# A change to a kernel

A Trainium2 kernel in raw Bass. Each change is traced through the code before it is run; then its result is given, and at the end why.

## The inputs

The reference program's inputs, by name, type and shape:

~~~text
x: float32 [32, 56, 512]
ctx_4096: float32 [32, 1500, 512]
L0_xattn_Wq: float32 [512, 512]
L0_xattn_bq: float32 [512]
L0_xattn_Wk: float32 [512, 512]
L0_xattn_bk: float32 [512]
L0_ffn_sign: float32 [512, 512]
L0_ffn_scale: float32 []
~~~

## The kernel

This version passes the check below.

~~~python
from contextlib import ExitStack
import concourse.bass as bass
from concourse import mybir
F32 = mybir.dt.float32
F32R = mybir.dt.float32r
ALU = mybir.AluOpType
ACT = mybir.ActivationFunctionType
AX_X = mybir.AxisListType.X
HALF = 64
QUAD = 32
QUADS = 4
GROUPS = 3
SLOTS = 8
LOW = -1e30
def xattn_ffn_kernel(nc, x, ctx_in, Wq, bq, Wk, bk, sign, scale, out):
    B, T, D = x.shape
    S = ctx_in.shape[1]
    STEPS = B // 2
    C = D // 128
    J = D // QUAD
    KT_N = 12
    Q = S // KT_N
    KPG = KT_N // GROUPS
    GK = KPG * Q
    R = HALF + T
    SCALE = float(D) ** -0.5
    EPS = 1e-5
    MAIN = Q // 16 * 16
    REST = Q - (QUADS - 1) * QUAD
    GAPS = QUAD - REST
    assert Q * KT_N == S and 96 < Q < 128 and T <= HALF and STEPS % 2 == 0 and J == 2 * SLOTS
    x_v = x.rearrange("(n b) t d -> n b t d", b=2)
    out_v = out.rearrange("(n b) t d -> n b t d", b=2)
    ctx_rows = ctx_in.rearrange("b s d -> (b s) d")
    with ExitStack() as stack:
        def sb(name, shape):
            return stack.enter_context(nc.sbuf_tensor(name, shape, F32))
        def sb_r(name, shape):
            return stack.enter_context(nc.sbuf_tensor(name, shape, F32R))
        def pb(name, shape):
            return stack.enter_context(nc.psum_tensor(name, shape, F32))
        def sem(name):
            return stack.enter_context(nc.semaphore(name))
        keys = [sb(f"keys{i}", [128, 2, KT_N, D]) for i in range(2)]
        turned = sb("turned", [128, SLOTS, 2, KT_N, QUAD])
        wk = keys[1][:, 0, 0:C, :]
        wq = keys[1][:, 1, 0:C, :]
        signs = keys[1][:, 0, KPG:KPG + C, :]
        wqk = sb("wqk", [128, C, D])
        qbias = sb("qbias", [128, C])
        crep = sb("crep", [128, D])
        cconst = sb("cconst", [128, 1])
        bqc = sb("bqc", [128, C])
        bkc = sb("bkc", [128, C])
        bprod = sb("bprod", [128, C])
        bsum = sb("bsum", [128, 1])
        signs_high = sb_r("signs_high", [128, C, D])
        signs_low = sb_r("signs_low", [128, C, D])
        gain_in = sb("gain_in", [1, 1])
        gain = sb("gain", [128, 1])
        gabs = sb("gabs", [128, 1])
        gexp = sb("gexp", [128, 1])
        glog = sb("glog", [128, 1])
        softplus = sb("softplus", [128, 1])
        ones = sb("ones", [128, 128])
        ident = sb("ident", [128, 128])
        minus_half = sb("minus_half", [128, 1])
        eps = sb("eps", [128, 1])
        x_norm = sb("x_norm", [128, D])
        x_res = sb("x_res", [128, D])
        xn = sb("xn", [128, D])
        xnT = sb("xnT", [128, C, 128])
        cprod = sb("cprod", [128, D])
        crow = [sb(f"crow{i}", [128, 1]) for i in range(2)]
        qT = sb("qT", [128, QUADS, C, 2, T])
        gmax = sb("gmax", [128, QUADS])
        smax = sb("smax", [128, 1])
        cmax = sb("cmax", [128, 1])
        ebias = sb("ebias", [128, 1])
        gsum = sb("gsum", [128, GROUPS])
        rsum = sb("rsum", [128, 1])
        rinv = sb("rinv", [128, 1])
        probs = sb("probs", [128, KT_N, 128])
        bkrep = probs[:, 0:C, :]
        probsT = sb("probsT", [128, KT_N, R])
        x1 = sb("x1", [128, D])
        x1n = sb("x1n", [128, D])
        x1nT_high = sb_r("x1nT_high", [128, C, R])
        x1nT_low = sb_r("x1nT_low", [128, C, R])
        result = sb("result", [128, D])
        xstat = sb("xstat", [128, 6])
        xmv = sb("xmv", [128, 2])
        xvar = sb("xvar", [128, 1])
        xrstd = sb("xrstd", [128, 1])
        ystat = sb("ystat", [128, 6])
        ymv = sb("ymv", [128, 2])
        yvar = sb("yvar", [128, 1])
        yrstd = sb("yrstd", [128, 1])
        scores = pb("scores", [128, QUADS, 512])
        bank_a = pb("bank_a", [128, 512])
        bank_b = pb("bank_b", [128, 512])
        bank_c = pb("bank_c", [128, 512])
        attended = pb("attended", [128, 512])
        wk_loaded = sem("wk_loaded")
        wq_loaded = sem("wq_loaded")
        b_loaded = sem("b_loaded")
        sign_loaded = sem("sign_loaded")
        gain_loaded = sem("gain_loaded")
        keys_loaded = [sem(f"keys_loaded{i}") for i in range(2)]
        x_norm_loaded = sem("x_norm_loaded")
        x_res_loaded = sem("x_res_loaded")
        out_stored = sem("out_stored")
        consts_ready = sem("consts_ready")
        ident_zero = sem("ident_zero")
        x_zeroed = sem("x_zeroed")
        bprod_ready = sem("bprod_ready")
        bsum_ready = sem("bsum_ready")
        brep_ready = sem("brep_ready")
        setup_small = sem("setup_small")
        smalls_copied = sem("smalls_copied")
        setup_mm = sem("setup_mm")
        wqk_act = sem("wqk_act")
        wqk_dve = sem("wqk_dve")
        psum_zeroed = sem("psum_zeroed")
        psum_set = sem("psum_set")
        gain_copied = sem("gain_copied")
        gabs_ready = sem("gabs_ready")
        gexp_ready = sem("gexp_ready")
        glog_ready = sem("glog_ready")
        softplus_ready = sem("softplus_ready")
        signs_high_ready = sem("signs_high_ready")
        signs_split = sem("signs_split")
        turned_ready = sem("turned_ready")
        turned_used = sem("turned_used")
        xstat_ready = sem("xstat_ready")
        xmv_ready = sem("xmv_ready")
        xvar_ready = sem("xvar_ready")
        xrstd_ready = sem("xrstd_ready")
        xn_ready = sem("xn_ready")
        crow_ready = sem("crow_ready")
        xT_full = sem("xT_full")
        xT_copied = sem("xT_copied")
        q_full = sem("q_full")
        q_copied = sem("q_copied")
        q_spread_act = sem("q_spread_act")
        q_spread_dve = sem("q_spread_dve")
        gmax_ready = sem("gmax_ready")
        smax_ready = sem("smax_ready")
        cmax_ready = sem("cmax_ready")
        ebias_ready = sem("ebias_ready")
        exp_ready = sem("exp_ready")
        rsum_ready = sem("rsum_ready")
        rinv_ready = sem("rinv_ready")
        probsT_full = sem("probsT_full")
        probsT_copied = sem("probsT_copied")
        attended_group = sem("attended_group")
        x1_ready = sem("x1_ready")
        ystat_ready = sem("ystat_ready")
        ymv_ready = sem("ymv_ready")
        yvar_ready = sem("yvar_ready")
        yrstd_ready = sem("yrstd_ready")
        x1n_ready = sem("x1n_ready")
        yT_full = sem("yT_full")
        y_high_ready = sem("y_high_ready")
        y_low_ready = sem("y_low_ready")
        ffn_full = sem("ffn_full")
        result_ready = sem("result_ready")
        block = stack.enter_context(nc.Block())
        def over_steps(engine, step):
            step(0, 0, 0)
            with engine.Fori(0, STEPS // 2 - 2) as i:
                step(i * 2 + 1, 1, i)
                step(i * 2 + 2, 0, i + 1)
            step(STEPS - 3, 1, STEPS // 2 - 2)
            step(STEPS - 2, 0, STEPS // 2 - 1)
            step(STEPS - 1, 1, STEPS // 2 - 1)
        def is_first(p):
            return isinstance(p, int) and p == 0
        def is_last(p, back=0):
            return isinstance(p, int) and p >= STEPS - 1 - back
        @block.sync
        def _(sp):
            def load_keys(p, par, g):
                for b in range(2):
                    dst = keys[par][:, b, KPG * g:KPG * (g + 1), :].rearrange("q k d -> q (k d)")
                    at = p * (2 * S) + (b * S + g * GK)
                    if is_last(p) and b == 1 and g == GROUPS - 1:
                        src = ctx_rows[at:at + GK, :].rearrange("(q k) d -> q (k d)", k=KPG)
                        sp.dma_start(dst[0:MAIN], src[0:MAIN]).then_inc(keys_loaded[par], 16)
                        sp.dma_start(dst[MAIN:Q], src[MAIN:Q]).then_inc(keys_loaded[par], 16)
                    else:
                        src = ctx_rows[bass.ds(at, 128 * KPG), :].rearrange("(q k) d -> q (k d)", k=KPG)
                        sp.dma_start(dst, src).then_inc(keys_loaded[par], 16)
            def load_x(p, dst, loaded):
                src = x_v[bass.ds(p, 1)].rearrange("n b t d -> (n b) t d")
                for b in range(2):
                    sp.dma_start(dst[b * HALF:b * HALF + T, :], src[b]).then_inc(loaded, 16)
            def store(p):
                dst = out_v[bass.ds(p, 1)].rearrange("n b t d -> (n b) t d")
                for b in range(2):
                    sp.dma_start(dst[b], result[b * HALF:b * HALF + T, :]).then_inc(out_stored, 16)
            sp.dma_start(wk, Wk.rearrange("(p c) x -> p c x", c=C)).then_inc(wk_loaded, 16)
            sp.dma_start(bqc[:], bq.rearrange("(p c) -> p c", c=C)).then_inc(b_loaded, 16)
            sp.dma_start(bkc[:], bk.rearrange("(p c) -> p c", c=C)).then_inc(b_loaded, 16)
            sp.dma_start(wq, Wq.rearrange("(p c) x -> p c x", c=C)).then_inc(wq_loaded, 16)
            sp.dma_start(gain_in[:], scale.rearrange("(a b) -> a b", a=1)).then_inc(gain_loaded, 16)
            sp.wait_ge(x_zeroed, 2)
            load_x(0, x_norm, x_norm_loaded)
            load_x(0, x_res, x_res_loaded)
            for g in range(GROUPS):
                load_keys(0, 0, g)
            sp.dma_start(signs, sign.rearrange("(c p) o -> p c o", p=128)).then_inc(sign_loaded, 16)
            sp.wait_ge(xn_ready, 1)
            load_x(1, x_norm, x_norm_loaded)
            sp.wait_ge(setup_mm, C)
            sp.wait_ge(signs_split, 1)
            for g in range(GROUPS):
                load_keys(1, 1, g)
            def step(p, par, half):
                if not is_first(p):
                    sp.wait_ge(x1_ready, p)
                    load_x(p, x_res, x_res_loaded)
                if not is_last(p, 1):
                    sp.wait_ge(xn_ready, p + 2)
                    load_x(p + 2, x_norm, x_norm_loaded)
                if not is_first(p):
                    sp.wait_ge(result_ready, p)
                    store(p - 1)
                if not is_last(p, 1):
                    for g in range(GROUPS):
                        sp.wait_ge(attended_group, p * GROUPS + g + 1)
                        load_keys(p + 2, par, g)
            over_steps(sp, step)
            sp.wait_ge(result_ready, STEPS)
            store(STEPS - 1)
            sp.wait_ge(out_stored, 32 * STEPS)
        @block.gpsimd
        def _(pool):
            nc.gpsimd.memset(ones[:], 1.0).then_inc(consts_ready, 1)
            nc.gpsimd.memset(x_norm[:], 0.0).then_inc(x_zeroed, 1)
            nc.gpsimd.memset(x_res[:], 0.0).then_inc(x_zeroed, 1)
            nc.gpsimd.memset(ident[:], 0.0).then_inc(ident_zero, 1)
            nc.gpsimd.memset(minus_half[:], -0.5).then_inc(consts_ready, 1)
            nc.gpsimd.memset(eps[:], EPS).then_inc(consts_ready, 1)
            pool.wait_ge(ident_zero, 1)
            nc.gpsimd.affine_select(out=ident[:], in_=ident[:], compare_op=ALU.not_equal, fill=1.0, base=0,
                                    pattern=[[-1, 128]], channel_multiplier=1).then_inc(consts_ready, 1)
            pool.wait_ge(consts_ready, 3)
            def x_rstd(p):
                pool.wait_ge(xmv_ready, p + 1)
                nc.gpsimd.tensor_tensor(xvar[0:R, :], xmv[0:R, 1:2], eps[0:R, :], ALU.add).then_inc(xvar_ready, 1)
                pool.wait_ge(xvar_ready, p + 1)
                nc.gpsimd.tensor_tensor(xrstd[0:R, :], xvar[0:R, :], minus_half[0:R, :],
                                        ALU.pow).then_inc(xrstd_ready, 1)
            def y_rstd(p):
                pool.wait_ge(ymv_ready, p + 1)
                nc.gpsimd.tensor_tensor(yvar[0:R, :], ymv[0:R, 1:2], eps[0:R, :], ALU.add).then_inc(yvar_ready, 1)
                pool.wait_ge(yvar_ready, p + 1)
                nc.gpsimd.tensor_tensor(yrstd[0:R, :], yvar[0:R, :], minus_half[0:R, :],
                                        ALU.pow).then_inc(yrstd_ready, 1)
            x_rstd(0)
            x_rstd(1)
            def step(p, par, half):
                if not is_first(p):
                    y_rstd(p - 1)
                if not is_last(p, 1):
                    x_rstd(p + 2)
            over_steps(pool, step)
            y_rstd(STEPS - 1)
        @block.scalar
        def _(act):
            def copy(out_ap, in_ap):
                return nc.scalar.activation(out_ap, in_ap, ACT.Copy)
            def x_copy(p):
                act.wait_ge(xT_full, p + 1)
                copy(xnT[:, :, 0:R], bank_a[:, 0:C * R].rearrange("p (c r) -> p c r", c=C)).then_inc(xT_copied, 1)
            def q_spread(p):
                act.wait_ge(q_copied, p + 1)
                for i in range(QUADS):
                    f = (i + 1) % QUADS
                    copy(qT[QUAD * i:QUAD * (i + 1), 1, :, :, :],
                         qT[QUAD * f:QUAD * (f + 1), 0, :, :, :]).then_inc(q_spread_act, 1)
            def exps(p):
                act.wait_ge(ebias_ready, p + 1)
                for g in range(GROUPS):
                    nc.scalar.activation(
                        probs[0:R, KPG * g:KPG * (g + 1), :].rearrange("r k (i c) -> r i k c", c=QUAD),
                        scores[0:R, :, KPG * QUAD * g:KPG * QUAD * (g + 1)].rearrange("r i (k c) -> r i k c", c=QUAD),
                        ACT.Exp, bias=ebias[0:R, :], scale=1.0, accum_out=gsum[0:R, g:g + 1]).then_inc(exp_ready, 1)
            def probs_copy(p, g):
                bank = (bank_c, bank_a, bank_b)[g]
                act.wait_ge(probsT_full, p * GROUPS + g + 1)
                copy(probsT[0:Q, KPG * g:KPG * (g + 1), :],
                     bank[0:Q, 0:KPG * R].rearrange("q (k r) -> q k r", r=R)).then_inc(probsT_copied, 1)
            def y_high(p):
                act.wait_ge(yT_full, p + 1)
                copy(x1nT_high[:, :, :],
                     bank_b[:, 0:C * R].rearrange("p (c r) -> p c r", c=C)).then_inc(y_high_ready, 1)
            act.wait_ge(gabs_ready, 1)
            nc.scalar.activation(gexp[:], gabs[:], ACT.Exp, scale=-1.0).then_inc(gexp_ready, 1)
            act.wait_ge(gexp_ready, 1)
            nc.scalar.activation(glog[:], gexp[:], ACT.Ln, bias=1.0).then_inc(glog_ready, 1)
            for xc in (0, 2):
                act.wait_ge(setup_mm, xc + 1)
                nc.scalar.activation(wqk[:, xc, :], scores[:, xc, :], ACT.Copy, scale=SCALE).then_inc(wqk_act, 1)
            x_copy(0)
            act.wait_ge(sign_loaded, 16)
            copy(signs_high[:, :, :], signs).then_inc(signs_high_ready, 1)
            q_spread(0)
            def step(p, par, half):
                if not is_last(p):
                    x_copy(p + 1)
                if not is_first(p):
                    y_high(p - 1)
                exps(p)
                if not is_last(p):
                    q_spread(p + 1)
                for g in range(GROUPS):
                    probs_copy(p, g)
            over_steps(act, step)
            y_high(STEPS - 1)
        @block.vector
        def _(dve):
            def turn(p, par, half, j):
                if not (is_first(p) and j < SLOTS):
                    dve.wait_ge(turned_used, p * J + (j - SLOTS + 1))
                nc.vector.transpose(
                    turned[:, j % SLOTS, :, :, :].rearrange("p b k c -> p (b k) c"),
                    keys[par][:, :, :, QUAD * j:QUAD * (j + 1)].rearrange("p b k c -> p (b k) c")
                ).then_inc(turned_ready, 1)
            def turns(p, par, half, js):
                if js[0] == 0:
                    dve.wait_ge(keys_loaded[par], half * 96 + 96 + (16 if is_last(p) else 0))
                for j in js:
                    turn(p, par, half, j)
            def x_stats(p):
                dve.wait_ge(x_norm_loaded, p * 32 + 32)
                nc.vector.bn_stats(xstat[0:R, :], x_norm[0:R, :]).then_inc(xstat_ready, 1)
            def x_aggregate(p):
                nc.vector.bn_aggr(xmv[0:R, :], xstat[0:R, :]).then_inc(xmv_ready, 1)
            def x_normalise(p):
                dve.wait_ge(xrstd_ready, p + 1)
                if not is_first(p):
                    dve.wait_ge(xT_full, p)
                nc.vector.tensor_scalar(xn[0:R, :], x_norm[0:R, :], xmv[0:R, 0:1], xrstd[0:R, :],
                                        ALU.subtract, ALU.mult).then_inc(xn_ready, 1)
            def c_column(p, par):
                dve.wait_ge(xn_ready, p + 1)
                nc.vector.tensor_tensor_reduce(out=cprod[0:R, :], in0=xn[0:R, :], in1=crep[0:R, :], scale=1.0,
                                               scalar=cconst[0:R, :], op0=ALU.mult, op1=ALU.add,
                                               accum_out=crow[par][0:R, :]).then_inc(crow_ready, 1)
            def q_add(p):
                dve.wait_ge(q_full, p + 1)
                nc.vector.tensor_tensor(qT[:, 0, :, :, :].rearrange("p c b t -> p c (b t)"),
                                        bank_c[:, 0:C * 2 * T].rearrange("p (c n) -> p c n", c=C),
                                        qbias[:, :].rearrange("p (c o) -> p c o", o=1).to_broadcast([128, C, 2 * T]),
                                        ALU.add).then_inc(q_copied, 1)
            def q_spread(p):
                dve.wait_ge(q_copied, p + 1)
                for i in (0, 2):
                    f = (i + 2) % QUADS
                    nc.vector.tensor_copy(qT[QUAD * i:QUAD * (i + 2), 2, :, :, :],
                                          qT[QUAD * f:QUAD * (f + 2), 0, :, :, :]).then_inc(q_spread_dve, 1)
                for i in range(QUADS):
                    f = (i + 3) % QUADS
                    nc.vector.tensor_copy(qT[QUAD * i:QUAD * (i + 1), 3, :, :, :],
                                          qT[QUAD * f:QUAD * (f + 1), 0, :, :, :]).then_inc(q_spread_dve, 1)
            def softmax_bias(p, par):
                dve.wait_ge(turned_used, p * J + J)
                nc.vector.reduce_max(gmax[0:R, :], scores[0:R, :, 0:KT_N * QUAD], AX_X).then_inc(gmax_ready, 1)
                dve.wait_ge(gmax_ready, p + 1)
                nc.vector.reduce_max(smax[0:R, :], gmax[0:R, :], AX_X).then_inc(smax_ready, 1)
                dve.wait_ge(smax_ready, p + 1)
                dve.wait_ge(crow_ready, p + 1)
                nc.vector.tensor_tensor(cmax[0:R, :], smax[0:R, :], crow[par][0:R, :], ALU.add).then_inc(cmax_ready, 1)
                dve.wait_ge(cmax_ready, p + 1)
                nc.vector.tensor_tensor(ebias[0:R, :], crow[par][0:R, :], cmax[0:R, :],
                                        ALU.subtract).then_inc(ebias_ready, 1)
            def row_sums(p):
                dve.wait_ge(exp_ready, (p + 1) * GROUPS)
                nc.vector.reduce_sum(rsum[0:R, :], gsum[0:R, :], AX_X).then_inc(rsum_ready, 1)
                dve.wait_ge(rsum_ready, p + 1)
                nc.vector.reciprocal(rinv[0:R, :], rsum[0:R, :]).then_inc(rinv_ready, 1)
            def residual(p):
                dve.wait_ge(attended_group, p * GROUPS + GROUPS)
                dve.wait_ge(rinv_ready, p + 1)
                dve.wait_ge(x_res_loaded, p * 32 + 32)
                nc.vector.scalar_tensor_tensor(out=x1[0:R, :], in0=attended[0:R, :], scalar=rinv[0:R, :],
                                               in1=x_res[0:R, :], op0=ALU.mult, op1=ALU.add).then_inc(x1_ready, 1)
            def x1_stats(p):
                dve.wait_ge(x1_ready, p + 1)
                nc.vector.bn_stats(ystat[0:R, :], x1[0:R, :]).then_inc(ystat_ready, 1)
            def x1_aggregate(p):
                nc.vector.bn_aggr(ymv[0:R, :], ystat[0:R, :]).then_inc(ymv_ready, 1)
            def x1_normalise(p):
                dve.wait_ge(yrstd_ready, p + 1)
                if not is_first(p):
                    dve.wait_ge(yT_full, p)
                nc.vector.tensor_scalar(x1n[0:R, :], x1[0:R, :], ymv[0:R, 0:1], yrstd[0:R, :],
                                        ALU.subtract, ALU.mult).then_inc(x1n_ready, 1)
            def y_low(p):
                dve.wait_ge(y_high_ready, p + 1)
                nc.vector.tensor_tensor(x1nT_low[:, :, :], bank_b[:, 0:C * R].rearrange("p (c r) -> p c r", c=C),
                                        x1nT_high[:, :, :].bitcast(F32), ALU.subtract).then_inc(y_low_ready, 1)
            def finish(p):
                dve.wait_ge(ffn_full, p + 1)
                if not is_first(p):
                    dve.wait_ge(out_stored, p * 32)
                nc.vector.scalar_tensor_tensor(out=result[0:R, :], in0=bank_a[0:R, :], scalar=softplus[0:R, :],
                                               in1=x1[0:R, :], op0=ALU.mult, op1=ALU.add).then_inc(result_ready, 1)
            dve.wait_ge(b_loaded, 32)
            nc.vector.tensor_tensor(bprod[:], bqc[:], bkc[:], ALU.mult).then_inc(bprod_ready, 1)
            dve.wait_ge(consts_ready, 4)
            for dc in range(C):
                nc.vector.tensor_scalar(bkrep[:, dc, :], ones[:], bkc[:, dc:dc + 1], None,
                                        ALU.mult).then_inc(brep_ready, 1)
            dve.wait_ge(bprod_ready, 1)
            nc.vector.reduce_sum(bsum[:], bprod[:], AX_X).then_inc(bsum_ready, 1)
            x_stats(0)
            dve.wait_ge(xstat_ready, 1)
            x_aggregate(0)
            x_normalise(0)
            dve.wait_ge(setup_small, 1)
            nc.vector.tensor_scalar(qbias[:], attended[:, 2:2 + C], SCALE, None, ALU.mult).then_inc(smalls_copied, 1)
            nc.vector.tensor_scalar(crep[:], bank_c[:, :], SCALE, None, ALU.mult).then_inc(smalls_copied, 1)
            nc.vector.tensor_scalar(cconst[:], attended[:, 0:1], SCALE, None, ALU.mult).then_inc(smalls_copied, 1)
            nc.vector.tensor_copy(gain[:], attended[:, 1:2]).then_inc(gain_copied, 1)
            dve.wait_ge(gain_copied, 1)
            nc.vector.scalar_tensor_tensor(out=gabs[:], in0=gain[:], scalar=-1.0, in1=gain[:],
                                           op0=ALU.mult, op1=ALU.max).then_inc(gabs_ready, 1)
            dve.wait_ge(smalls_copied, 3)
            c_column(0, 0)
            nc.vector.memset(attended[:, :], 0.0).then_inc(psum_zeroed, 1)
            for xc in (1, 3):
                dve.wait_ge(setup_mm, xc + 1)
                nc.vector.tensor_scalar(wqk[:, xc, :], scores[:, xc, :], SCALE, None, ALU.mult).then_inc(wqk_dve, 1)
            dve.wait_ge(glog_ready, 1)
            nc.vector.scalar_tensor_tensor(out=softplus[:], in0=gain[:], scalar=0.0, in1=glog[:],
                                           op0=ALU.max, op1=ALU.add).then_inc(softplus_ready, 1)
            dve.wait_ge(wqk_act, 2)
            dve.wait_ge(wqk_dve, 2)
            nc.vector.memset(scores[:, :, :], 0.0).then_inc(psum_zeroed, 1)
            dve.wait_ge(psum_zeroed, 2)
            nc.vector.memset(
                scores[:, QUADS - 1, 0:KT_N * QUAD].rearrange("p (k c) -> p k c", c=QUAD)[:, :, REST:QUAD],
                LOW).then_inc(psum_set, 1)
            x_stats(1)
            dve.wait_ge(xstat_ready, 2)
            x_aggregate(1)
            q_add(0)
            q_spread(0)
            x_normalise(1)
            c_column(1, 1)
            dve.wait_ge(signs_high_ready, 1)
            nc.vector.tensor_tensor(signs_low[:, :, :], signs, signs_high[:, :, :].bitcast(F32),
                                    ALU.subtract).then_inc(signs_split, 1)
            dve.wait_ge(softplus_ready, 1)
            turns(0, 0, 0, range(0, SLOTS))
            def step(p, par, half):
                first, last = is_first(p), is_last(p)
                turns(p, par, half, (SLOTS, SLOTS + 1))
                if not first:
                    residual(p - 1)
                turns(p, par, half, (SLOTS + 2,))
                if not first:
                    x1_stats(p - 1)
                    dve.wait_ge(ystat_ready, p)
                turns(p, par, half, (SLOTS + 3,))
                if not first:
                    x1_aggregate(p - 1)
                turns(p, par, half, (SLOTS + 4, SLOTS + 5))
                if not first:
                    x1_normalise(p - 1)
                turns(p, par, half, (SLOTS + 6, SLOTS + 7))
                softmax_bias(p, par)
                if not first:
                    y_low(p - 1)
                if not last:
                    q_add(p + 1)
                    q_spread(p + 1)
                if not first:
                    finish(p - 1)
                row_sums(p)
                nxt = (p + 1, 1 - par, half + par)
                if not last:
                    turns(*nxt, (0, 1))
                if not is_last(p, 1):
                    x_stats(p + 2)
                    dve.wait_ge(xstat_ready, p + 3)
                if not last:
                    turns(*nxt, (2,))
                if not is_last(p, 1):
                    x_aggregate(p + 2)
                if not last:
                    turns(*nxt, (3, 4))
                if not is_last(p, 1):
                    x_normalise(p + 2)
                if not last:
                    turns(*nxt, (5,))
                if not is_last(p, 1):
                    c_column(p + 2, par)
                if not last:
                    turns(*nxt, (6, 7))
            over_steps(dve, step)
            p = STEPS - 1
            residual(p)
            x1_stats(p)
            dve.wait_ge(ystat_ready, p + 1)
            x1_aggregate(p)
            x1_normalise(p)
            y_low(p)
            finish(p)
        @block.tensor
        def _(pe):
            def transpose_x(p):
                pe.wait_ge(xn_ready, p + 1)
                for c in range(C):
                    mm = pe.transpose(bank_a[:, c * R:(c + 1) * R], xn[0:R, c * 128:(c + 1) * 128], ident[0:R, 0:R])
                mm.then_inc(xT_full, 1)
            def transpose_y(p):
                pe.wait_ge(x1n_ready, p + 1)
                for c in range(C):
                    mm = pe.transpose(bank_b[:, c * R:(c + 1) * R], x1n[0:R, c * 128:(c + 1) * 128], ident[0:R, 0:R])
                mm.then_inc(yT_full, 1)
            xnT_b = xnT[:, :, :].rearrange("p c (b h) -> p c b h", b=2)
            def queries(p):
                pe.wait_ge(xT_copied, p + 1)
                for yc in range(C):
                    for xc in range(C):
                        mm = pe.matmul(bank_c[:, yc * 2 * T:(yc + 1) * 2 * T], wqk[:, xc, yc * 128:(yc + 1) * 128],
                                       xnT_b[:, xc, :, 0:T], start=(xc == 0), stop=(xc == C - 1))
                mm.then_inc(q_full, 1)
            def transpose_probs(p):
                for g in range(GROUPS):
                    bank = (bank_c, bank_a, bank_b)[g]
                    pe.wait_ge(exp_ready, p * GROUPS + g + 1)
                    if g == 0 and not is_last(p):
                        pe.wait_ge(q_copied, p + 2)
                    if g == 1 and not is_first(p):
                        pe.wait_ge(result_ready, p)
                    for k in range(KPG):
                        mm = pe.transpose(bank[0:Q, k * R:(k + 1) * R], probs[0:R, KPG * g + k, 0:Q], ident[0:R, 0:R])
                    mm.then_inc(probsT_full, 1)
            def attend(p, par):
                if not is_first(p):
                    pe.wait_ge(x1_ready, p)
                for g in range(GROUPS):
                    pe.wait_ge(probsT_copied, p * GROUPS + g + 1)
                    for k in range(KPG * g, KPG * (g + 1)):
                        for b in range(2):
                            mm = pe.matmul(attended[b * HALF:b * HALF + T, :], probsT[0:Q, k, b * HALF:b * HALF + T],
                                           keys[par][0:Q, b, k, :], start=(k == 0), stop=(k == KT_N - 1))
                    mm.then_inc(attended_group, 1)
            def score(p):
                pe.wait_ge(q_spread_act, p * QUADS + QUADS)
                pe.wait_ge(q_spread_dve, p * 6 + 6)
                if not is_first(p):
                    pe.wait_ge(exp_ready, p * GROUPS)
                for j in range(J):
                    pe.wait_ge(turned_ready, p * J + j + 1)
                    for i in range(QUADS):
                        n = REST if i == QUADS - 1 else QUAD
                        rows = slice(QUAD * i, QUAD * (i + 1))
                        columns = scores[:, i, 0:KT_N * QUAD].rearrange("p (k c) -> p k c", c=QUAD)
                        for b in range(2):
                            mm = pe.matmul(columns[b * HALF:b * HALF + T, :, 0:n],
                                           qT[rows, (j - i) % QUADS, j // QUADS, b, :],
                                           turned[rows, j % SLOTS, b, :, 0:n], start=(j == 0), stop=(j == J - 1))
                    mm.then_inc(turned_used, 1)
            def feed_forward(p):
                pe.wait_ge(y_high_ready, p + 1)
                if is_first(p):
                    pe.wait_ge(signs_split, 1)
                for c in range(C):
                    pe.matmul(bank_a[0:R, :], x1nT_high[:, c, :], signs_high[:, c, :], start=(c == 0), stop=False)
                    pe.matmul(bank_a[0:R, :], x1nT_high[:, c, :], signs_low[:, c, :], start=False, stop=False)
                pe.wait_ge(y_low_ready, p + 1)
                for c in range(C):
                    mm = pe.matmul(bank_a[0:R, :], x1nT_low[:, c, :], signs_high[:, c, :], start=False,
                                   stop=(c == C - 1))
                mm.then_inc(ffn_full, 1)
            def keep_warm(bank, times):
                for _ in range(times):
                    pe.matmul(bank[:, 0:128], ones[:, :], ones[:, :], start=True, stop=True)
            pe.wait_ge(consts_ready, 1)
            keep_warm(bank_a, 12)
            pe.wait_ge(b_loaded, 32)
            pe.wait_ge(brep_ready, C)
            pe.wait_ge(wk_loaded, 16)
            for yc in range(C):
                for dc in range(C):
                    pe.matmul(attended[:, 2 + yc:3 + yc], wk[:, dc, yc * 128:(yc + 1) * 128], bqc[:, dc:dc + 1],
                              start=(dc == 0), stop=(dc == C - 1))
            pe.wait_ge(wq_loaded, 16)
            for dc in range(C):
                pe.matmul(bank_c[:, :], bkrep[:, dc, :], wq[:, dc, :], start=(dc == 0), stop=(dc == C - 1))
            pe.wait_ge(consts_ready, 4)
            pe.wait_ge(bsum_ready, 1)
            pe.matmul(attended[:, 0:1], ones[:, :], bsum[:, :], start=True, stop=True)
            pe.wait_ge(gain_loaded, 16)
            pe.matmul(attended[:, 1:2], ones[0:1, :], gain_in[:, :], start=True, stop=True).then_inc(setup_small, 1)
            for xc in range(C):
                for dc in range(C):
                    mm = pe.matmul(scores[:, xc, :], wq[:, dc, xc * 128:(xc + 1) * 128], wk[:, dc, :],
                                   start=(dc == 0), stop=(dc == C - 1))
                mm.then_inc(setup_mm, 1)
            transpose_x(0)
            pe.wait_ge(wqk_act, 2)
            pe.wait_ge(wqk_dve, 2)
            pe.wait_ge(smalls_copied, 3)
            queries(0)
            pe.wait_ge(psum_zeroed, 2)
            pe.wait_ge(psum_set, 1)
            def step(p, par, half):
                first, last = is_first(p), is_last(p)
                score(p)
                if not last:
                    transpose_x(p + 1)
                if not first:
                    transpose_y(p - 1)
                if not last:
                    queries(p + 1)
                if not first:
                    feed_forward(p - 1)
                transpose_probs(p)
                attend(p, par)
            over_steps(pe, step)
            p = STEPS - 1
            keep_warm(scores[:, 0, :], 13)
            transpose_y(p)
            feed_forward(p)
_INS = ["x", "ctx_4096", "L0_xattn_Wq", "L0_xattn_bq", "L0_xattn_Wk", "L0_xattn_bk", "L0_ffn_sign", "L0_ffn_scale"]
def kernel(**inputs):
    import numpy as _np
    import concourse.bacc as _bacc
    from concourse import mybir as _mybir
    from concourse.bass_utils import run_bass_kernel_spmd as _run
    nc = _bacc.Bacc("TRN2", target_bir_lowering=False, num_devices=1)
    arrays, args = {}, []
    for name in _INS:
        a = _np.ascontiguousarray(inputs[name])
        if a.ndim == 0:
            a = a.reshape(1)
        arrays[f"in_{name}"] = a
        args.append(nc.dram_tensor(f"in_{name}", a.shape, _mybir.dt.from_np(a.dtype), kind="ExternalInput").ap())
    args.append(nc.dram_tensor("out_0", inputs["x"].shape, _mybir.dt.from_np(_np.dtype("float32")),
                               kind="ExternalOutput").ap())
    xattn_ffn_kernel(nc, *args)
    r = _run(nc, [arrays], core_ids=[0])
    return r.results[0]["out_0"]
~~~

## The check

Each version is built for the chip and then run in the instruction-level simulator with its race detector on. The run must end, and the outputs must be finite and agree with the reference within bounds. A version can fail by a data race, a semaphore race, a deadlock, NaN or inf, wrong values, a read of memory that it has not written, or a refusal by the build. The simulator fills memory that was never written with NaN and refuses most reads of bytes that still belong to an earlier tile.

## Change 1, to the kernel above

~~~diff
--- before.py
+++ after.py
@@ -288,7 +288,7 @@
                         scores[0:R, :, KPG * QUAD * g:KPG * QUAD * (g + 1)].rearrange("r i (k c) -> r i k c", c=QUAD),
                         ACT.Exp, bias=ebias[0:R, :], scale=1.0, accum_out=gsum[0:R, g:g + 1]).then_inc(exp_ready, 1)
             def probs_copy(p, g):
-                bank = (bank_c, bank_a, bank_b)[g]
+                bank = (bank_b[:, :], scores[:, 0, :], scores[:, 1, :])[g]
                 act.wait_ge(probsT_full, p * GROUPS + g + 1)
                 copy(probsT[0:Q, KPG * g:KPG * (g + 1), :],
                      bank[0:Q, 0:KPG * R].rearrange("q (k r) -> q k r", r=R)).then_inc(probsT_copied, 1)
@@ -532,12 +532,8 @@
                 mm.then_inc(q_full, 1)
             def transpose_probs(p):
                 for g in range(GROUPS):
-                    bank = (bank_c, bank_a, bank_b)[g]
-                    pe.wait_ge(exp_ready, p * GROUPS + g + 1)
-                    if g == 0 and not is_last(p):
-                        pe.wait_ge(q_copied, p + 2)
-                    if g == 1 and not is_first(p):
-                        pe.wait_ge(result_ready, p)
+                    bank = (bank_b[:, :], scores[:, 0, :], scores[:, 1, :])[g]
+                    pe.wait_ge(exp_ready, p * GROUPS + (1 if g == 0 else GROUPS))
                     for k in range(KPG):
                         mm = pe.transpose(bank[0:Q, k * R:(k + 1) * R], probs[0:R, KPG * g + k, 0:Q], ident[0:R, 0:R])
                     mm.then_inc(probsT_full, 1)
@@ -546,6 +542,8 @@
                     pe.wait_ge(x1_ready, p)
                 for g in range(GROUPS):
                     pe.wait_ge(probsT_copied, p * GROUPS + g + 1)
+                    if g == GROUPS - 1 and not is_first(p):
+                        pe.wait_ge(result_ready, p)
                     for k in range(KPG * g, KPG * (g + 1)):
                         for b in range(2):
                             mm = pe.matmul(attended[b * HALF:b * HALF + T, :], probsT[0:Q, k, b * HALF:b * HALF + T],
~~~

### Trace

1. Hunks.
   - Hunk 1 (`probs_copy`, ACT): the source banks for g=0,1,2 go from bank_c, bank_a, bank_b to bank_b, scores bank 0, scores bank 1.
   - Hunk 2 (`transpose_probs`, PE): the destinations change likewise. The `exp_ready` target is 3p+1 for g=0 and 3p+3 for g=1,2. The waits `q_copied >= p+2` and `result_ready >= p` go.
   - Hunk 3 (`attend`, PE): `result_ready >= p` appears before the g=2 matmuls, for p>0.

2. Shapes: J=16 gives D=512 and C=4, with KPG=4 and R=64+T≤128. Each group writes 4R≤512 fp32 columns, so it fits one 2 KiB bank. `scores[:, 0, :]` is a 2-D view, sliced as `keep_warm` slices it. ACT may read PSUM and PE may write it. Both tuples name the same bank for each g, so each copy reads [0:Q, 0:4R] as just transposed.

3. Can bank_b at g=0 overwrite unread y data? `transpose_y(p-1)` writes it, and `y_high` and `y_low` read it. In step p, `feed_forward(p-1)` executes `pe.wait_ge(y_low_ready, p)` before `transpose_probs(p)`, and y_high_ready before that. At p=0 there is no y data. At p=1 the target is 1, met by y_low(0). In the other direction, `transpose_y(p)` comes after `attend(p)`, which waited for probsT_copied 3p+3. This holds for the epilogue too.

4. Can g=1 overwrite scores that exps(p) still reads? Each exp reads all four banks. g=1 waits for exp_ready 3p+3: 3 at p=0, 6 at p=1, 3·STEPS at the end. These increments come from one ACT queue, which the Trainium skill calls strict FIFO, and they are attached to the activations. DVE's `reduce_max` precedes ebias_ready, which precedes the exps. Neither engine then touches scores bank 0 or 1 except through the copies.

5. Bank collisions during the copies? At g=1 PE writes scores 0 while ACT may copy bank_b; at g=2 PE writes scores 1 while ACT may copy scores 0. The banks differ. During g=0 the remaining exps read scores while PE writes bank_b. The next `score(p+1)` starts after probsT_copied 3p+3, and so does `keep_warm(scores[:, 0, :], 13)`.

6. Does persistent content of scores get lost? The LOW padding lies in `scores[:, QUADS - 1, ...]`, bank 3, untouched. In banks 0 and 1 the score matmuls use n=32 and cover all 384 used columns with start at j=0, so live rows are overwritten whatever the transposes left in bits or data.

7. Rows T..63, if T<64, held zeros from the memset and are in exps' range 0:R. The transposes reach rows 0:Q and now leave old exp values there. Are these harmful? Row maximum subtraction through ebias keeps those values in about [0,1]. Next time that row has values in [0,1], zeros and LOW, a finite maximum and a positive sum. Its probabilities become transpose columns between T and 63, which `probsT[0:Q, k, b * HALF:b * HALF + T]` skips; `store` skips the row as well. The suspicion closes with finite, unused values.

8. Removed q_copied wait: it protected bank_c from the transposes. bank_c now has, within the steps, only `queries`. `queries(p+1)` overwrites what q_add(p) reads; `score(p)` first waits for q_spread_dve 6p+6, and those increments follow q_copied p+1. For p=0 the target is 6. qT needs no PE wait here: q_add(p+1) follows turned_used 16p+16.

9. Moved result_ready wait: bank_a is read by `finish(p-1)`. Its next writer is `transpose_x(p+2)` in step p+1, after attend(p) g=2. At p=1, transpose_x(3) in step 2 follows result_ready 1. For the last step, `feed_forward(STEPS-1)` follows result_ready STEPS-1. Within step p, transpose_x(p+1) and feed_forward(p-1) are separated by `pe.wait_ge(xT_copied, p + 2)` in queries(p+1). x1 is also safe: residual(p) waits for attended_group 3p+3, which follows the moved wait.

10. Deadlock? finish(p-1) needs ffn_full p, issued before `transpose_probs(p)`, and out_stored 32(p-1), from store(p-2) in SP step p-1. That store needs result_ready p-1 and earlier loads, not attended_group of step p. DVE runs finish(p-1) before row_sums(p), needing from PE only work that PE has already issued. ACT's q_spread(p+1) before the copies needs q_full p+2, likewise issued before the transposes. No cycle.

11. Other reuse: exps(p+1) overwrite probs only after ACT passed probsT_full 3p+3. probs_copy(p+1) overwrites probsT after PE signals later transposes, behind attend(p) in PE's in-order matmul stream. The wait inside the attended accumulation adds no write to that bank.

12. Weighing: no fault was found. The riskiest new access is the g=1 transpose into scores bank 0, closed by `pe.wait_ge(exp_ready, p * GROUPS + (1 if g == 0 else GROUPS))` before it and the probsT_copied waits in `attend` after it. The stale gap rows come second and stay finite and unused. The forecast is that the version passes.

Verdict before the run: it passes the check (chance of passing: 92 in 100).

### Result

The version passed the check. It also gave the right result on a Trainium2 chip.

## Why change 1 passed

A near version deadlocked:

~~~text
DeadlockException: Deadlock detected!
simulate(): machine quiescent with 44 timeline(s) still parked — deadlock:
  core 0 I-1674: parked on SemWait { wait: SyncWait { sync_type: semaphore, id: 164, ant_name: Some("result_ready"), wait_mode: sem_ge_reg, wait_value: None, wait_reg: Some("PE_tmp_1477") }, receive_overhead_ns: 29 }
  core 0 I-2777: parked on SemWait { wait: SyncWait { sync_type: semaphore, id: 164, ant_name: Some("result_ready"), wait_mode: sem_ge_reg, wait_value: None, wait_reg: Some("SP_tmp_99") }, receive_overhead_ns: 0 }
[cut]
~~~

From that version to this one:

~~~diff
--- before.py
+++ after.py
@@ -515,6 +515,4 @@
             def transpose_x(p):
                 pe.wait_ge(xn_ready, p + 1)
-                if not (is_first(p) or isinstance(p, int) and p == 1):
-                    pe.wait_ge(result_ready, p - 1)
                 for c in range(C):
                     mm = pe.transpose(bank_a[:, c * R:(c + 1) * R], xn[0:R, c * 128:(c + 1) * 128], ident[0:R, 0:R])
@@ -545,4 +543,6 @@
                 for g in range(GROUPS):
                     pe.wait_ge(probsT_copied, p * GROUPS + g + 1)
+                    if g == GROUPS - 1 and not is_first(p):
+                        pe.wait_ge(result_ready, p)
                     for k in range(KPG * g, KPG * (g + 1)):
                         for b in range(2):
~~~

The easiest place to break is bank_a. `finish(p-1)` on DVE reads it, and PE next writes it in `transpose_x(p+2)`, in step p+1. The order comes from `pe.wait_ge(result_ready, p)` before the g=2 matmuls of `attend(p)`. By then PE has issued `feed_forward(p-1)`, whose `ffn_full` lets `finish(p-1)` raise `result_ready` to p, so the wait can be met.

The near version waits inside `transpose_x(p)` for `result_ready >= p - 1`. Step p calls `transpose_x(p + 1)`, so the target is p, but `feed_forward(p-1)` stands later in that same step. The exemption covers arguments 0 and 1 only. In step 1, `transpose_x(2)` therefore waits for 1, which needs `finish(0)`, `ffn_full` 1 and `feed_forward(0)`, behind the wait on PE's own stream.

The message fits: I-1674 is parked on `result_ready` with `PE_tmp_1477`, and I-2777, with `SP_tmp_99`, is likely the wait before `store(p - 1)`. The parked iteration is not printed; step 1 follows from the code. The deciding rule is from the code: a wait must not precede, on the same engine, the instruction its increment depends on.

The new banks hold too: g=1 and g=2 wait for all three exps before writing scores banks 0 and 1.

The trace in hindsight. The forecast was right. Step 9 decided it for bank_a: the moved wait precedes `transpose_x(p+2)`. Step 10 showed that the wait can be met, since `ffn_full` p comes from work issued before `transpose_probs(p)`; step 4 closed the scores banks. The counts hold: `exp_ready` 3p+3, `q_spread_dve` 6p+6, `turned_used` 16p+16, `out_stored` 32(p-1). No step rests on left-out lines. The passing run and the right result on the chip agree with step 7, that the old values in the gap rows stay harmless, and with the absence of a cycle in step 10.

To carry over. When a wait that guards a reused PSUM bank is moved in a software-pipelined PE stream, check both sides: it must stand before the bank's next writer and after the PE work that the awaited increment depends on, with the helper's argument substituted at each call.
